# A change to a kernel

A Trainium2 kernel in raw Bass. Each change is traced through the code before it is run; then its result is given, and at the end why.

## The inputs

From the reference program:

~~~python
kernel_name = 'mk_gnn_ffn_d2_gnn_r16_6e0166'
~~~

The reference program's inputs, by name, type and shape:

~~~text
x: float32 [6250, 256]
src: int32 [100000]
dst: int32 [100000]
edge_attr_64: float32 [100000, 64]
edge_weight: float32 [100000]
L0_gnn_w_self: float32 [256, 256]
L0_gnn_w_neigh: float32 [256, 256]
L0_ffn_sW1: float32 [256, 256]
L0_ffn_sb1: float32 [256]
L0_ffn_sW2: float32 [256, 128]
L0_ffn_sb2: float32 [128]
L0_ffn_sW3: float32 [128, 256]
L0_ffn_sb3: float32 [256]
L0_ffn_eW1: float32 [4, 256, 128]
L0_ffn_eb1: float32 [4, 128]
L0_ffn_eW2: float32 [4, 128, 64]
L0_ffn_eb2: float32 [4, 64]
L0_ffn_eW3: float32 [4, 64, 256]
L0_ffn_eb3: float32 [4, 256]
L0_ffn_gW: float32 [256, 4]
L0_ffn_gb: float32 [4]
L1_gnn_u: float32 [64, 128]
L1_gnn_W1: float32 [448, 512]
L1_gnn_b1: float32 [512]
L1_gnn_W2: float32 [512, 256]
L1_gnn_b2: float32 [256]
L1_ffn_Wg: float32 [8, 256]
L1_ffn_bg: float32 [8]
L1_ffn_W1: float32 [8, 1024, 256]
L1_ffn_b1: float32 [8, 1024]
L1_ffn_W2: float32 [8, 256, 1024]
L1_ffn_b2: float32 [8, 256]
~~~

## The kernel

This version passes the check below. Parts that the changes do not touch are left out, as marked.

~~~python
import concourse.bass as bass
from concourse import mybir
from contextlib import ExitStack
import itertools
import math
P = 128
D = 256
N = 6250
NT = -(-N // P)
NP = NT * P
G = 7
NG = NT // G
# ... lines 13 to 17 left out
NB = NT + 1
# ... lines 19 to 30 left out
NI4 = -(-(-(-E // (P * RUN)) + NT - 1) // STEP4) * STEP4
# ... lines 32 to 41 left out
ITEMS4 = tuple((c1 - c0) // RUN + NT - 1 for c0, c1 in SEGMENTS)
# ... lines 43 to 46 left out
assert COUNT_ITS * SLOTS + 1 == NT + 1
assert COUNT_ITS * SLOTS + NT + 1 - SLOTS <= FIRST
NRANK = RANKS * (UNTIL - FIRST) // 8
assert NRANK >= NT + 1
# ... lines 51 to 54 left out
NX = 8
HX = 1024
# ... lines 57 to 92 left out
    def add(self, instruction):
        self.n += 1
        instruction.then_inc(self.sem, 1)
    def sync(self):
        self.engine.wait_ge(self.sem, self.base + self.n)
def wide(v, n):
    return v.unsqueeze(2).to_broadcast([P, v.shape[1], n])
# ... lines 100 to 112 left out
def build(nc, a, out):
# ... lines 114 to 122 left out
    with ctx:
# ... lines 124 to 129 left out
        psum = ctx.enter_context(nc.psum_tensor("psum", [P, 8, 512], f32))
# ... lines 131 to 134 left out
        xr = sb("xr", [P, NT, D])
        rstd = sb("rstd", [P, NT])
        nmr = sb("nmr", [P, NT])
# ... lines 138 to 141 left out
        arena = sb("arena", [P, ARENA])
# ... lines 143 to 175 left out
        def top_two(own, gt, g1, rev, n, k0=0, k1=G):
            t = slice(k0, k1)
            for v, o, eq, sc, key, src in (("v1", "o1", "eq", "sc", "k1", "g"), ("v2", "o2", "eq2", "sc2", "k2", "g2")):
# ... lines 179 to 185 left out
                own.add(nc.vector.tensor_tensor(gt[sc][:, t, :], gt[eq][:, t, :], rev[:, 0:n].unsqueeze(1).to_broadcast([P, k1 - k0, n]), ALU.mult))
# ... lines 187 to 191 left out
        def two_weights(own, g1, k0=0, k1=G):
# ... lines 193 to 200 left out
        if True:
# ... lines 202 to 236 left out
            ddif = sb("ddif", [P, NT], f32, ph)
            geq = sb("geq", [P, IJ, NT], f32, ph)
            prod = sb("prod", [P, IJ, NT], f32, ph)
# ... lines 240 to 270 left out
            with nc.Block() as block:
                @block.sync
                def _(sp):
# ... lines 274 to 291 left out
                    sp.dma_start(item_d.unsqueeze(0), row4_i[:, :, :]).then_inc(s_rst, 16)
# ... lines 293 to 351 left out
                def _(act):
# ... lines 353 to 376 left out
                    act.dma_start(xd_d[NX * CAP:NX * CAP + SPARE * P, :].rearrange("(r p) d -> p r d", p=P),
                                  zero[:, :].unsqueeze(1).to_broadcast([P, SPARE, ED])).then_inc(s_xdz, 16)
# ... lines 379 to 410 left out
                def _(dve):
# ... lines 412 to 431 left out
                    nc.vector.tensor_tensor(below[:, :, :], ends_f[:, :].unsqueeze(2).to_broadcast([EQ, 2 * EJ, NB]),
                                            thr[0:EQ, :].unsqueeze(1).to_broadcast([EQ, 2 * EJ, NB]), ALU.is_lt).then_inc(s_cum, 1)
                    for g in range(NG):
# ... lines 435 to 445 left out
                        if g == 3:
# ... lines 447 to 451 left out
                            nc.vector.scalar_tensor_tensor(it_src[:, :], src_p, float(NT), src_t, ALU.mult, ALU.add).then_inc(s_ec, 1)
# ... lines 453 to 477 left out
                    def item_tables(first, end):
# ... lines 479 to 481 left out
                        own.add(nc.vector.tensor_tensor(geq[:, :, :], iend[:, 0:NT].unsqueeze(1).to_broadcast([P, IJ, NT]),
                                                        item_f[:, :].unsqueeze(2).to_broadcast([P, IJ, NT]), ALU.is_le))
# ... lines 484 to 487 left out
                        own.add(nc.vector.tensor_tensor(ddif[:, :], dif[:, 1:NB], dif[:, 0:NT], ALU.subtract))
                        own.sync()
                        own.add(nc.vector.tensor_tensor(prod[:, :, :], geq[:, :, :],
                                                        ddif[:, :].unsqueeze(1).to_broadcast([P, IJ, NT]), ALU.mult))
# ... lines 492 to 500 left out
                    own.add(nc.vector.tensor_tensor(upto[:, :, :], item_f[:, :].unsqueeze(2).to_broadcast([P, IJ, NB]),
                                                    c0_i[:, 0:NB].unsqueeze(1).to_broadcast([P, IJ, NB]), ALU.subtract))
# ... lines 503 to 507 left out
                    own.add(nc.vector.tensor_tensor(upto[:, :, :], upto[:, :, :], ni[:, :].unsqueeze(1).to_broadcast([P, IJ, NB]), ALU.min))
# ... lines 509 to 536 left out
                    def onehots(i, u, run):
                        dve.wait_ge(s_mm, i + 1)
                        nc.vector.scalar_tensor_tensor(
                            hot[:, u, :, :], iota_p.unsqueeze(1).to_broadcast([P, RUN, P]), tile_b0[:, ds(i, 1)],
                            dst_c[:, ds((run - 1) * RUN, RUN)].unsqueeze(2).to_broadcast([P, RUN, P]), ALU.add, ALU.is_equal).then_inc(s_hot, 1)
# ... lines 542 to 615 left out
                def _(pe):
# ... lines 617 to 630 left out
                    for j in range(IJ):
                        nc.tensor.matmul(psum[:, 7, j * P:(j + 1) * P], tab[:, 0, j:j + 1].to_broadcast([P, P]), ident[:, :], start=True, stop=True)
# ... lines 633 to 671 left out
        s_hc5 = sem("l1_hidden")
# ... lines 673 to 679 left out
        gate_room = Room(arena, ARENA - (NT + 2) * NX, ARENA)
        logit2 = sb("logit2", [P, NT, NX], f32, gate_room)
        fgc = sb("fgc", [P, 2, NX], f32, gate_room)
        ph3 = Room(arena, NC + PARTS * SC * ER, ARENA - (NT + 2) * NX)
        if True:
# ... lines 685 to 698 left out
            xs = sb("xs", [P, G, D], f32, ph3)
            yr = sb("yr", [P, G, D], f32, ph3)
            tT = sb("tT", [P, 4, 4, P], f32, ph3)
            ss = sb("ss", [P, G], f32, ph3)
            nrm = sb("nrm", [P, G], f32, ph3)
            rn = sb("rn", [P, G], f32, ph3)
            ln = {n: sb("ln_" + n, s, f32, ph3) for n, s in
                  (("stats", [P, G, 6]), ("mv", [P, G, 2]), ("sd", [P, G]), ("rstd", [P, G]), ("nmr", [P, G]))}
            yT = sb("yT", [P, 2, G * P], f32, ph3)
            h2 = sb("h2", [P, 3, G * P], f32, ph3)
            fg = h2[:, 0, 0:2 * NX].rearrange("p (c e) -> p c e", c=2)
            rev_i = h2[:, 1, 0:8].bitcast(i32)
            gt = {n: sb("gt_" + n, [P, G, 4], f32, ph3) for n in ("l", "e", "g", "eq", "sc", "o1", "g2", "sc2", "o2")}
            gt["eq2"] = gt["eq"]
            g1 = {n: sb("g1_" + n, [P, G], f32, ph3) for n in ("m", "s", "r", "v1", "k1", "v2", "k2", "d", "x", "t", "w1", "w2")}
            cf = sb("cf", [P, G, 5], f32, ph3)
            cfT = sb("cfT", [5, G * P], f32, ph3)
            gw1 = sb("gw1", [P, 2, 4, P], f32, ph3)
            def nth(c, g):
                return len(CHAINS) * g + c
            def tiles_to(c, g):
                return G * g + c * len(CHAINS[0])
            def span(c):
                return slice(CHAINS[c][0], CHAINS[c][-1] + 1)
            def columns(c):
                return slice(CHAINS[c][0] * P, (CHAINS[c][-1] + 1) * P)
            def tile_of(c, bank, i):
                return psum[:, 4 * c + bank + i // 2, i % 2 * D:(i % 2 + 1) * D]
            def gate_part(c):
                return psum[:, 4 * c, 0:len(CHAINS[c]) * NX]
            gate_sums = psum[:, 3, 0:NX]
            aggT = sums[0:EA + 1, :, :]
            twice = sums[0:2 * EA, :, :]
            rows4 = spare[:, 0:STEP4 * RUN * ER].rearrange("p (u c f) -> p u c f", u=STEP4, c=RUN)
            tables = spare[:, STEP4 * RUN * ER:STEP4 * RUN * ER + 3 * NL].rearrange("p (n i) -> p n i", n=3)
            items4, tile_bi, tile_b = tables[0:2, 0, :].bitcast(i32), tables[:, 1, :].bitcast(i32), tables[:, 2, :]
            degrees = spare[0:NB, STEP4 * RUN * ER + 3 * NL:STEP4 * RUN * ER + 3 * NL + P]
            hot4 = h1[:, :, :].rearrange("p m n -> p (m n)")[:, 0:RING * RUN * P].rearrange("p (u c n) -> p u c n", u=RING, c=RUN)
            iota4 = psum[:, RING - 1, 0:P]
            def bank4(u):
                return u % RING if u % RING < RING - 1 else u % RING - HALF4
            def freed4(u):
                return u + 1 + HALF4 if bank4(u) == RING - 1 - HALF4 else u + 1
            LANDED = tuple(tuple(sum(16 * EACH for b in range(c1 // EACH) if b % TURNS == turn) for turn in range(TURNS)) for c0, c1 in SEGMENTS)
            weights = Room(arena, 0, ARENA)
            fw2 = sb("fw2", [P, NX, HX // P, D], f32, weights)
            fb1 = sb("fb1", [P, NX, HX // P], f32, weights)
            ph6 = Room(arena, weights.at, ARENA - (NT + 2) * NX)
            run0 = sb("run0", [P, NX], f32, ph6)
            run6 = sb("run6", [P, NX], f32, ph6)
            gw1e = spare[0:2 * EA, 3 * G * ED + D:3 * G * ED + D + 4 * P].rearrange("p (m n) -> p m n", m=4)
            u0 = sb("u0", [P, 1], f32, ph6)
            gb1 = sb("gb1", [P, 4], f32, ph6)
            hbias = sb("hbias", [P, 4], f32, ph6)
            gw2 = sb("gw2", [P, 4, D + NX], f32, ph6)
            gb2 = spare[:, 3 * G * ED:3 * G * ED + D]
            gb2c = sb("gb2c", [P, 2], f32, ph6)
            fbg = spare[:, 3 * G * ED + D + 4 * P + 0 * NX:3 * G * ED + D + 4 * P + 1 * NX]
            rev5 = spare[:, 3 * G * ED + D + 4 * P + 1 * NX:3 * G * ED + D + 4 * P + 2 * NX]
            rev5_i = spare[:, 3 * G * ED + D + 4 * P + 2 * NX:3 * G * ED + D + 4 * P + 3 * NX].bitcast(i32)
            spread = sb("spread", [P, G, P], f32, ph6)
            xs6 = spare[:, 0:3 * G * ED].rearrange("p (u k d) -> p u k d", u=3, k=G)
            token = sb("token", [P, NT], i32, ph6)
            hx5 = sb("hx5", [P, 4, G * P], f32, ph6)
            h5 = sb("h5", [P, 4, G * P], f32, ph6)
            gw1u = h5[:, :, 0:P]
            gw2T = h5[:, :, P:3 * P]
            ln6 = {n: sb("ln6_" + n, s, f32, ph6) for n, s in
                   (("stats", [P, G, 6]), ("mv", [P, G, 2]), ("sd", [P, G]), ("rstd", [P, G]), ("nmr", [P, G]), ("nil", [P, 4]))}
            gt5 = {n: sb("gt5_" + n, [P, G, NX], f32, ph6) for n in ("g", "eq", "sc", "o1", "g2", "eq2", "sc2", "o2")}
            both6 = sb("both6", [P, G, NX], f32, ph6)
            cnt6 = sb("cnt6", [P, NX], f32, ph6)
            bas6 = sb("bas6", [P, NX], f32, ph6)
            pos6 = sb("pos6", [P, G, NX], f32, ph6)
            sel6 = sb("sel6", [P, 2, G, NX], f32, ph6)
            pl6 = sb("pl6", [P, 2, G], f32, ph6)
            id6 = sb("id6", [P, 3, 2, G], i32, ph6)
            run_i = sb("run_i", [P, NX], i32, ph6)
            g5 = {n: sb("g5_" + n, [P, G], f32, ph6) for n in ("v1", "k1", "v2", "k2", "d", "x", "t", "w1", "w2")}
            off_i = sb("off_i", [1, NTAB], i32, ph6)
            part_i = spare[:, 3 * G * ED + D + 4 * P + 3 * NX:3 * G * ED + D + 4 * P + 4 * NX].bitcast(i32)
            s_c5 = sem("l1_constants")
            s_lgp = sem("gate_parts_in_psum")
            s_lge = sem("gate_parts_moved")
            s_own4 = sem("later_vector_own")
            s_one = sem("l1_onehot_ready")
            s_prd = sem("l1_products")
            s_add = sem("l1_added")
            s_row4 = [sem(f"l1_rows_loaded{u}") for u in range(STEP4)]
            s_deg = sem("l1_degrees_in_psum")
            s_deg_in = sem("l1_degrees_moved")
            s_w3 = sem("weights")
            s_own3 = sem("l0_vector_own")
            s_c3 = sem("l0_constants")
            s_xs = sem("l0_normalised")
            s_t1 = sem("l0_transposed")
            s_t1c = sem("l0_columns")
            s_gnn = sem("l0_gnn_products")
            s_ss = sem("l0_squares")
            s_nrm = sem("l0_norms")
            s_v3 = sem("l0_variance")
            s_sd3 = sem("l0_deviation")
            s_ln3 = sem("l0_rstd")
            s_y = sem("l0_ffn_rows")
            s_t2 = sem("l0_ffn_transposed")
            s_yT = sem("l0_ffn_columns")
            s_lg = sem("l0_logits")
            s_mx = sem("l0_shifted")
            s_ex = sem("l0_exponentials")
            s_df = sem("l0_gate_gap")
            s_ex2 = sem("l0_gate_ratio")
            s_cf = sem("l0_coefficients")
            s_h1 = sem("l0_hidden1_products")
            s_h1c = sem("l0_hidden1")
            s_h2 = sem("l0_hidden2_products")
            s_h2c = sem("l0_hidden2")
            s_cT = sem("l0_coefficients_transposed")
            s_cTc = sem("l0_coefficient_columns")
            s_gbr = sem("l0_gates_spread")
            s_h2g = sem("l0_hidden2_gated")
            s_y3 = sem("l0_ffn_products")
            s_x2 = sem("l0_rows_done")
            s_hxo = [sem(f"l1_part_out{c}") for c in range(len(CHAINS))]
            with nc.Block() as block:
                @block.sync
                def _(sp):
                    attr = a["attr"].rearrange("(p c) f -> p c f", p=P)
                    for dst, src in (
                        (gw1[:, :, :, :], a["g_W1"][0:D, :].rearrange("(c p) (m n) -> p c m n", p=P, n=P)),
                        (w_self[:, :, :], a["w_self"].rearrange("(c p) n -> p c n", p=P)),
                        (w_neigh[:, :, :], a["w_neigh"].rearrange("(c p) n -> p c n", p=P)),
                        (w1[:, :, 0:2, :], a["sW1"].rearrange("(c p) (m n) -> p c m n", p=P, n=P)),
                        (w2s[:, :, :], a["sW2"].rearrange("(c p) n -> p c n", p=P)),
# ... lines 832 to 835 left out
                        (b3[4:5, :], a["sb3"].unsqueeze(0)),
                        (gw[:, :, :], a["gW"].rearrange("(c p) n -> p c n", p=P)),
                        (fg[:, :, :], a["f_Wg"].rearrange("(c p) e -> p c e", p=P)),
                        (gb[:, :], a["gb"].unsqueeze(0)),
                        (b1[:, 0:2], a["sb1"].rearrange("(m p) -> p m", p=P)),
                        (b1[:, 2:6], a["eb1"].rearrange("e p -> p e")),
                        (b2[:, 0:1], a["sb2"].unsqueeze(1)),
# ... lines 843 to 856 left out
                    with nc.allow_non_contiguous_dma(reason="a few hundred biases"):
                        for dst, src in (
                            (gw1e[0:EA, :, :], a["g_W1"][D:D + EA, :].rearrange("p (m n) -> p m n", n=P)),
                            (gw1e[EA:2 * EA, :, :], a["g_W1"][D:D + EA, :].rearrange("p (m n) -> p m n", n=P)),
                            (gw1u, a["g_W1"][D + EA:D + EA + P, :].rearrange("p (m n) -> p m n", n=P)),
                            (u0[:, :], a["g_u"][0, :].unsqueeze(1)),
                            (gb1[:, :], a["g_b1"].rearrange("(m p) -> p m", p=P)),
                            (gw2[:, :, 0:D], a["g_W2"].rearrange("(m p) n -> p m n", p=P)),
                            (gw2T[:, 0:2, :], a["g_W2T"][0:P, :].rearrange("p (h n) -> p h n", h=2)),
                            (gw2T[:, 2:4, :], a["g_W2T"][P:D, :].rearrange("p (h n) -> p h n", h=2)),
                            (gb2[:, :], a["g_b2"].partition_broadcast(P)),
                            (gb2c[:, :], a["g_b2"].rearrange("(c p) -> p c", p=P)),
# ... lines 869 to 873 left out
                    sp.dma_start(degrees_d.unsqueeze(0), aggT[EA:EA + 1, :, :]).then_inc(s_deg_in, 16)
# ... lines 875 to 878 left out
                def _(pool):
# ... lines 880 to 906 left out
                    for g in range(NG):
                        x = xr[:, g * G:(g + 1) * G, :]
                        pool.tensor_tensor(x, x, gb2[:, :].unsqueeze(1).to_broadcast([P, G, D]), ALU.add).then_inc(s_c5, 1)
                @block.scalar
                def _(act):
# ... lines 912 to 1009 left out
                    act.wait_ge(s_t1, NT)
# ... lines 1011 to 1035 left out
                def _(pe):
# ... lines 1037 to 1132 left out
                    def part(c, g):
# ... lines 1134 to 1149 left out
                        for i, k in enumerate(CHAINS[c]):
                            for j in range(2):
                                last = nc.tensor.matmul(gate_part(c)[:, i * NX:(i + 1) * NX], yT[:, j, k * P:(k + 1) * P], fgc[:, j, :],
# ... lines 1153 to 1194 left out
                def _(dve):
# ... lines 1196 to 1288 left out
                    def gate_rows2(c, g):
                        dve.wait_ge(s_lgp, nth(c, g) + 2)
                        nc.vector.tensor_tensor(logit2[:, tiles(c, g), :], gate_part(c).rearrange("p (k e) -> p k e", e=NX),
# ... lines 1292 to 1294 left out
                    nc.vector.scalar_tensor_tensor(fgc[:, :, :], gate_sums.unsqueeze(1).to_broadcast([P, 2, NX]), -1.0 / D, fg[:, :, :],
# ... lines 1296 to 1342 left out
                    dve.wait_ge(s_t1, NT)
# ... lines 1344 to 1348 left out
                    def onehots(it, u):
                        dve.wait_ge(s_row4[u], it * 16 + 16)
                        dve.wait_ge(s_prd, STEP4 - RING + it * STEP4 + u + 1)
                        nc.vector.scalar_tensor_tensor(
                            hot4[:, u % RING, :, :], iota4.unsqueeze(1).to_broadcast([P, RUN, P]), tile_b[:, ds(it * STEP4 + u, 1)],
                            rows4[:, u, :, EA + 1:EA + 2].bitcast(i32).to_broadcast([P, RUN, P]), ALU.add, ALU.is_equal).then_inc(s_one, 1)
                    for u in range(HALF4):
                        onehots(0, u)
                    def add(it, u, tile):
                        dve.wait_ge(s_prd, STEP4 + it * STEP4 + u + 1)
                        dve.wait_ge(s_add, RING + it * STEP4 + u)
                        there = aggT[:, ds(tile, 1), :].squeeze(1)
                        nc.vector.tensor_tensor(there, there, psum[0:EA + 1, bank4(u), 0:P], ALU.add).then_inc(s_add, 1)
# ... lines 1362 to 1390 left out
        if True:
# ... lines 1392 to 1415 left out
            flat = h5[:, :, :].rearrange("p m n -> p (m n)")
# ... lines 1417 to 1445 left out
            s_u5 = sem("l1_global_product")
            s_hadd = sem("l1_parts_added")
# ... lines 1448 to 1450 left out
            s_gl6 = sem("moe_first_terms")
            s_df6 = sem("moe_gate_gap")
            s_ex6 = sem("moe_gate_ratio")
            with nc.Block() as block:
                @block.sync
                def _(sp):
                    for g in range(1, NG):
                        sp.dma_start(twice[EA:2 * EA, g * G:(g + 1) * G, :], twice[0:EA, g * G:(g + 1) * G, :]).then_inc(s_deg_in, 16)
                    def second_weights(e):
                        sp.dma_start(fw2[:, e, :, :], a["f_W2"][e].rearrange("(m p) n -> p m n", p=P)).then_inc(s_w7, 16)
# ... lines 1461 to 1486 left out
                    sp.wait_ge(s_o5, NT)
                    for u in range(2):
                        load_wide(u, u)
                    sp.wait_ge(s_x3, NT)
                    sp.dma_start(out["y"][(NT - G) * P:NP, :].rearrange("(t p) d -> p t d", p=P), xr[:, NT - G:NT, :]).then_inc(s_sum, 16)
# ... lines 1492 to 1527 left out
                def _(pool):
                    pool.iota(rev5_i[:, :], pattern=[[-1, NX]], base=NX, channel_multiplier=0).then_inc(s_c5, 1)
                    pool.iota(run_i[:, :], pattern=[[CAP, NX]], base=-1, channel_multiplier=0).then_inc(s_c5, 1)
                    pool.iota(token[:, :], pattern=[[P, NT]], base=0, channel_multiplier=1).then_inc(s_c5, 1)
# ... lines 1532 to 1605 left out
                def _(act):
# ... lines 1607 to 1615 left out
                    def hidden(g):
                        for q in range(8):
                            m, (c0, c1) = q % 4, HALVES[q // 4]
                            act.wait_ge(s_hadd, g * 8 + q + 1)
                            nc.scalar.activation(h5[:, m, c0:c1], h5[:, m, c0:c1], ACT.Relu,
                                                 bias=hbias[:, m:m + 1]).then_inc(s_hc5, 1)
# ... lines 1622 to 1634 left out
                    hidden(0)
                    act.wait_ge(s_t5, PHASES * 2 + 4)
                    node_rows(2)
                    for g in range(1, NG):
                        deviation(ln6, g - 1, s_v6, s_sd6)
                        gate_rows(g - 1)
                        hidden(g)
                        ratio(g - 1)
                        if g + 2 < NG:
                            act.wait_ge(s_t5, PHASES * 2 + (g + 1) * 2 + 2)
                            node_rows(g + 2)
                    deviation(ln6, NG - 1, s_v6, s_sd6)
                    gate_rows(NG - 1)
                    act.wait_ge(s_w7, 16 * (NX + 2))
                    act.wait_ge(s_tab, FIRST_TABLE)
                    act.wait_ge(s_sum, 16 * STORED)
                    act.sem_inc(s_yb, 1)
                    def wide_relu(j, e, m):
                        act.wait_ge(s_const, 1)
                        act.wait_ge(s_m1, j * M + m + 2)
                        for i in range(2):
                            nc.scalar.activation(wide_hT[:, m + i, :], psum[:, 1 + m // 2, i * W:(i + 1) * W], ACT.Relu,
                                                 bias=fb1[:, ds(e, 1), m + i]).then_inc(s_hta, 1)
                    def wide_weigh(j, u, e):
                        act.wait_ge(s_meta, j + 1)
                        for h in range(2):
                            act.wait_ge(s_const, 1)
                            act.wait_ge(s_yb, j * 2 + h + 2)
                            nc.scalar.activation(wide_y[:, u, h, :], wide_y[:, u, h, :], ACT.Copy,
                                                 scale=wide_meta[:, u, h, ds(e + 1, 1)]).then_inc(s_yw, 1)
                    def wide_block(j, u):
                        e = act.value_load(etab[0:1, ds(j, 1)], min_val=0, max_val=NX - 1)
                        wide_relu(j, e, 0)
                        if isinstance(j, int) and j == 0:
                            ratio(NG - 1)
                        wide_relu(j, e, 4)
                        wide_weigh(j, u, e)
                    for u in range(2):
                        wide_block(u, u)
                    with act.Fori(1, NFIRST // 2) as it:
                        for u in range(2):
                            wide_block(it * 2 + u, u)
                    act.wait_ge(s_tab, TABLES)
                    with act.Fori(NFIRST // 2, NWIDE // 2) as it:
                        for u in range(2):
                            wide_block(it * 2 + u, u)
                    def narrow(j, u):
                        e = act.value_load(etab[0:1, ds(j + NARROW, 1)], min_val=0, max_val=NX - 1)
                        for m in (0, 4):
                            act.wait_ge(s_const, 1)
                            act.wait_ge(s_m1, j * M + m + 2 + M * NWIDE)
                            for i in range(2):
                                nc.scalar.activation(hT[:, m + i, :], psum[:, 1 + m // 2, i * P:(i + 1) * P], ACT.Relu,
                                                     bias=fb1[:, ds(e, 1), m + i]).then_inc(s_hta, 1)
                        act.wait_ge(s_yb, j + 2 + ADDED)
                        act.wait_ge(s_const, 1)
                        act.wait_ge(s_meta, j + 1 + TURNED)
                        nc.scalar.activation(yb[:, u, :], yb[:, u, :], ACT.Copy, scale=meta[:, u, ds(e + 1, 1)]).then_inc(s_yw, 1)
                    with act.Fori(0, NBLK // 2) as it:
                        for u in range(2):
                            narrow(it * 2 + u, u)
                    narrow(NBLK - 1, 0)
                @block.tensor
# ... lines 1698 to 1711 stand in the diff
                            nc.tensor.matmul(psum[0:2 * EA, n, 0:c1 - c0], ones[:, 0:2 * EA], spread[:, c0 // P:c1 // P, :].rearrange("p k n -> p (k n)"),
                                             start=True, stop=True).then_inc(s_t5, 1)
                    def hidden(g):
                        pe.wait_ge(s_tc5, PHASES * 2 + g * 2 + 2)
                        pe.wait_ge(s_x3, g * G)
                        for q in range(8):
                            m, (c0, c1) = q % 4, HALVES[q // 4]
                            if q >= 4 and q % 2 == 0:
                                pe.wait_ge(s_hadd, g * 8 + q - 2)
                            low = EA * (q % 2) if g else 0
                            mean = twice[low:low + EA, ds(g * G + c0 // P, (c1 - c0) // P), :].rearrange("p k n -> p (k n)")
                            nc.tensor.matmul(psum[:, 4 + q % 4, 0:c1 - c0], gw1e[low:low + EA, m, :], mean, start=True, stop=True).then_inc(s_h5, 1)
                    def counts(g):
                        bank = 7 if g == NG - 1 else 3
                        pe.wait_ge(s_n7, g + 1)
                        nc.tensor.matmul(psum[:, bank, 0:NX], ones[:, :], cnt6[:, :], start=True, stop=True)
                        nc.tensor.matmul(psum[:, bank, NX:2 * NX], upper[:, :], cnt6[:, :], start=True, stop=True).then_inc(s_o7, 1)
                    def node(g, k):
                        if k in (0, 4):
                            pe.wait_ge(s_hc5, PHASES * 4 + g * 8 + k + 4)
                        if k == 0:
                            pe.wait_ge(s_hadd, g * 8 + 8)
                        if k >= 4:
                            pe.wait_ge(s_x3, g * G + k - 3)
# ... lines 1736 to 1745 stand in the diff
                        hidden(g)
                        if g + 1 < NG:
                            reciprocals(g + 1)
                        for k in range(G):
                            if k == 4:
                                counts(g - 1)
                            node(g, k)
                    pe.wait_ge(s_tab, FIRST_TABLE)
                    def expert(j):
                        return pe.value_load(etab[0:1, ds(j, 1)], min_val=0, max_val=NX - 1)
                    def wide_transpose(j, u, n):
                        pe.wait_ge(s_in[u], n)
                        if not isinstance(j, int):
                            pe.wait_ge(s_xc, j)
                        for c in range(2):
                            for h in range(2):
                                last = nc.tensor.transpose(psum[:, 0, c * W + h * P:c * W + (h + 1) * P],
                                                           wide_x[:, u, h, c * P:(c + 1) * P], ident[:, :])
                        last.then_inc(s_xt, 1)
                    wide_transpose(0, 0, 32)
                    pe.wait_ge(s_w7, 16 * (NX + 2))
                    pe.wait_ge(s_pl7, NG - 1)
                    def wide_block(j, u, n):
                        e = expert(j)
                        pe.wait_ge(s_xc, j + 1)
                        for m in range(M):
                            for c in range(2):
                                last = nc.tensor.matmul(psum[:, 1 + m // 2, m % 2 * W:(m % 2 + 1) * W],
                                                        wide_w[:, u, c, m * P:(m + 1) * P], wide_xT[:, c, :],
                                                        start=c == 0, stop=c == 1)
                            last.then_inc(s_m1, 1)
                        wide_transpose(j + 1, 1 - u, n)
                        if isinstance(j, int) and j == 0:
                            counts(NG - 1)
                        for h in range(2):
                            for m in range(M):
                                if h == 0 and m % 2 == 0:
                                    pe.wait_ge((s_hta, s_htd)[m // 2 % 2], j * (M // 2) + m // 4 * 2 + 2)
                                if h == 0 and m == 0:
                                    pe.wait_ge(s_yb, j * 2 + 1)
                                last = nc.tensor.matmul(psum[:, 5 + h, 0:D], wide_hT[:, m, h * P:(h + 1) * P],
                                                        fw2[:, ds(e, 1), m, :].squeeze(1), start=m == 0, stop=m == M - 1)
                            last.then_inc(s_m2, 1)
                    for u in range(2):
                        wide_block(u, u, 32 + u * 32)
                    with pe.Fori(1, NFIRST // 2) as it:
                        for u in range(2):
                            wide_block(it * 2 + u, u, it * 32 + 32 + u * 32)
                    pe.wait_ge(s_tab, TABLES)
                    with pe.Fori(NFIRST // 2, NWIDE // 2) as it:
                        for u in range(2):
                            wide_block(it * 2 + u, u, it * 32 + 32 + u * 32)
                    def transpose_x(j, u, n):
                        pe.wait_ge(s_in[u], n + LOADED)
                        pe.wait_ge(s_xc, j + TURNED)
                        for c in range(2):
                            last = nc.tensor.transpose(psum[:, 0, c * P:(c + 1) * P], xb[:, u, c * P:(c + 1) * P], ident[:, :])
                        last.then_inc(s_xt, 1)
                    def hidden(j, u, n):
                        pe.wait_ge(s_xc, j + 1 + TURNED)
                        pe.wait_ge(s_wn[u], n)
                        for m in range(M):
                            for c in range(2):
                                last = nc.tensor.matmul(psum[:, 1 + m // 2, m % 2 * P:(m % 2 + 1) * P],
                                                        wide_w[:, u, c, m * P:(m + 1) * P], xbT[:, u, c, :], start=c == 0, stop=c == 1)
                            last.then_inc(s_m1, 1)
                    def rows(j, u, e):
                        for m in range(M):
                            if m % 2 == 0:
                                pe.wait_ge((s_hta, s_htd)[m // 2 % 2], j * (M // 2) + m // 4 * 2 + 2 + HALF_M)
                            if m == 0:
                                pe.wait_ge(s_yb, j + ADDED)
                            last = nc.tensor.matmul(psum[:, 5 + u, 0:D], hT[:, m, :], fw2[:, ds(e, 1), m, :].squeeze(1), start=m == 0, stop=m == M - 1)
                        last.then_inc(s_m2, 1)
                    transpose_x(0, 0, 16)
                    with pe.Fori(0, NBLK // 2) as it:
                        for u in range(2):
                            j = it * 2 + u
                            now = expert(j + NARROW)
                            hidden(j, u, it * 16 + 16)
                            transpose_x(j + 1, 1 - u, it * 16 + 16 + u * 16)
                            rows(j, u, now)
                    now = expert(NBLK - 1 + NARROW)
                    hidden(NBLK - 1, 0, NBLK // 2 * 16 + 16)
                    rows(NBLK - 1, 0, now)
                @block.vector
                def _(dve):
                    own = Chain(dve, s_own5)
                    dve.wait_ge(s_c5, NG + 6)
                    own.add(nc.vector.tensor_copy(rev5[:, :], rev5_i[:, :]))
# ... lines 1836 to 1846 stand in the diff
                            if g == 1:
                                dve.wait_ge(s_deg_in, 32 + 16 * (NG - 1))
                            high = 2 * EA if g else EA
                            mean = twice[0:high, ds(g * G + c0 // P, (c1 - c0) // P), :]
                            nc.vector.tensor_tensor(mean, mean, psum[0:high, n, 0:c1 - c0].rearrange("p (k n) -> p k n", n=P), ALU.mult).then_inc(s_tc5, 1)
                    def add_parts(g):
                        dve.wait_ge(s_hx, g * 16 + 16)
                        for q in range(8):
                            m, (c0, c1) = q % 4, HALVES[q // 4]
                            dve.wait_ge(s_h5, PHASES * 4 + g * 8 + q + 1)
                            nc.vector.tensor_tensor(h5[:, m, c0:c1], psum[:, 4 + q % 4, 0:c1 - c0], hx5[:, m, c0:c1], ALU.add).then_inc(s_hadd, 1)
                    def statistics(g, k):
                        dve.wait_ge(s_x3, g * G + k + 1)
                        last = nc.vector.bn_stats(ln6["stats"][:, k, :], xr[:, ds(g * G + k, 1), :].squeeze(1))
                        if k == G - 1:
                            own.add(last)
                    def node_sums(g, ks):
                        for k in ks:
                            dve.wait_ge(s_o5, g * G + k + 1)
                            own.add(nc.vector.tensor_tensor(gt5["g"][:, k, :], psum[:, 4 + k % 4, D:D + NX], logit2[:, g * G + k, :], ALU.add))
                            x = xr[:, ds(g * G + k, 1), :].squeeze(1)
                            nc.vector.tensor_tensor(x, psum[:, 4 + k % 4, 0:D], x, ALU.add).then_inc(s_x3, 1)
                            if k:
                                statistics(g, k - 1)
                            if k == G - 1:
                                statistics(g, k)
                    def deviations(g):
                        own.sync()
                        for k in range(G):
                            last = nc.vector.bn_aggr(ln6["mv"][:, k, :], ln6["stats"][:, k, :])
                        last.then_inc(s_v6, 1)
                        dve.wait_ge(s_sd6, PHASES + g + 1)
                        own.add(nc.vector.reciprocal(ln6["rstd"][:, :], ln6["sd"][:, :]))
                        own.sync()
                        nc.vector.scalar_tensor_tensor(ln6["nmr"][:, :], ln6["mv"][:, :, 0], -1.0, ln6["rstd"][:, :],
                                                       ALU.mult, ALU.mult).then_inc(s_ln6, 1)
                    def gates(g):
                        own.add(nc.vector.tensor_tensor(gt5["g"][:, :, :], gt5["g"][:, :, :], wide(ln6["rstd"][:, :], NX), ALU.mult))
                        own.sync()
                        own.add(nc.vector.tensor_tensor(gt5["g"][:, :, :], gt5["g"][:, :, :], fbg[:, :].unsqueeze(1).to_broadcast([P, G, NX]), ALU.add))
                        own.sync()
                        top_two(own, gt5, g5, rev5, NX)
                        nc.vector.tensor_tensor(g5["d"][:, :], g5["v2"][:, :], g5["v1"][:, :], ALU.subtract).then_inc(s_df6, 1)
                        dve.wait_ge(s_ex6, g + 1)
                        two_weights(own, g5)
                        own.add(nc.vector.tensor_copy(xs6[:, g % 3, :, D].bitcast(i32), token[:, ds(g * G, G)]))
                        own.add(nc.vector.tensor_tensor(gt5["sc"][:, :, :], gt5["o1"][:, :, :], wide(g5["w1"][:, :], NX), ALU.mult))
                        own.add(nc.vector.tensor_tensor(gt5["sc2"][:, :, :], gt5["o2"][:, :, :], wide(g5["w2"][:, :], NX), ALU.mult))
                        own.add(nc.vector.tensor_tensor(both6[:, :, :], gt5["o1"][:, :, :], gt5["o2"][:, :, :], ALU.add))
                        own.sync()
                        nc.vector.tensor_reduce(cnt6[:, :], both6[:, :, :].rearrange("p t e -> p e t"), AX.X, ALU.add).then_inc(s_n7, 1)
                        own.add(nc.vector.tensor_tensor(xs6[:, g % 3, :, D + 1:ED], gt5["sc"][:, :, :], gt5["sc2"][:, :, :], ALU.add))
                    def places(g):
                        dve.wait_ge(s_o7, g + 1)
                        own.add(nc.vector.tensor_tensor(bas6[:, :], psum[:, 7 if g == NG - 1 else 3, NX:2 * NX], run6[:, :], ALU.add))
                        own.sync()
                        own.add(nc.vector.tensor_tensor(run6[:, :], psum[:, 7 if g == NG - 1 else 3, 0:NX], run6[:, :], ALU.add))
                        for e in range(NX):
                            own.add(nc.vector.tensor_tensor_scan(pos6[:, :, e], both6[:, :, e], both6[:, :, e], bas6[:, e:e + 1], ALU.add, ALU.bypass))
                        own.sync()
                        for n, of in enumerate(("o1", "o2")):
                            own.add(nc.vector.tensor_tensor(sel6[:, n, :, :], gt5[of][:, :, :], pos6[:, :, :], ALU.mult))
                        own.sync()
                        for n in range(2):
                            own.add(nc.vector.tensor_reduce(pl6[:, n, :], sel6[:, n, :, :], AX.X, ALU.add))
                        own.sync()
                        nc.vector.tensor_copy(id6[:, g % 3, :, :], pl6[:, :, :]).then_inc(s_pl7, 1)
                        own.sync()
# ... lines 1915 to 1920 stand in the diff
                        own.add(nc.vector.tensor_scalar(nb_s[:, :], nb_i[:, :], 8, None, ALU.arith_shift_right))
                        own.sync()
                        own.add(nc.vector.tensor_copy(more8[:, :], nb_s[:, :]))
                        own.sync()
                        if start is not None:
                            own.add(nc.vector.scalar_tensor_tensor(more8[:, :], start[:, 0:NX], -1.0 / W, more8[:, :], ALU.mult, ALU.add))
                            own.sync()
                        own.add(nc.vector.tensor_tensor_scan(jump8[:, k, :], more8[:, :], more8[:, :], 0.0, ALU.add, ALU.bypass))
                        own.sync()
                        own.add(nc.vector.tensor_scalar(end8[:, k, 1:NX + 1], jump8[:, k, :], float(limit), float(W), ALU.min, ALU.mult))
                        own.sync()
                        own.add(nc.vector.tensor_tensor(full, end8[:, k, 1:NX + 1], end8[:, k, 0:NX], ALU.subtract))
                    def expert_rows(k, a0, a1):
                        own.add(nc.vector.tensor_tensor(ge8[:, a0:a1, :], end8[0:1, k, 1:NX + 1].unsqueeze(1).to_broadcast([1, a1 - a0, NX]),
                                                        off_f[:, a0:a1].unsqueeze(2).to_broadcast([1, a1 - a0, NX]), ALU.is_le))
                        own.sync()
                        own.add(nc.vector.tensor_reduce(row_b[:, a0:a1], ge8[:, a0:a1, 0:NX - 1], AX.X, ALU.add))
                        own.sync()
                        own.add(nc.vector.tensor_copy(etab[:, a0:a1], row_b[:, a0:a1]))
                        own.add(nc.vector.tensor_tensor(ge8[:, a0:a1, :], ge8[:, a0:a1, :],
                                                        jump8[0:1, k, :].unsqueeze(1).to_broadcast([1, a1 - a0, NX]), ALU.mult))
                        own.sync()
                        own.add(nc.vector.tensor_reduce(row_b[:, a0:a1], ge8[:, a0:a1, :], AX.X, ALU.add))
                        own.sync()
                    def places_of(a0, a1):
                        own.add(nc.vector.tensor_tensor(row_b[:, a0:a1], off_f[:, a0:a1], row_b[:, a0:a1], ALU.add))
                        own.sync()
                        own.add(nc.vector.tensor_copy(rtab[:, a0:a1], row_b[:, a0:a1]))
                        own.sync()
                        dve.sem_inc(s_tab, 1)
                    def early_counts():
                        own.add(nc.vector.tensor_tensor(early8[:, :], run6[:, :], run0[:, :], ALU.subtract))
                    def first_table():
                        own.sync()
                        own.add(nc.vector.tensor_copy(nb_i[:, :], early8[:, :]))
                        own.add(nc.vector.tensor_copy(off_f[:, :], off_i[:, :]))
                        own.add(nc.vector.memset(end8[:, :, 0:1], 0.0))
                        own.add(nc.vector.memset(used8[:, NX:NX + 1], 0.0))
                        own.sync()
                        blocks_of(0, 0, NFIRST, used8[:, 0:NX], None, NFIRST)
                        own.sync()
                        own.add(nc.vector.tensor_scalar(jump8[:, 0, :], used8[:, 0:NX], -1.0, float(CAP), ALU.mult, ALU.add))
                        own.sync()
                        expert_rows(0, 0, NFIRST)
                        places_of(0, NFIRST)
                    def fillers():
                        nc.vector.memset(zero8[:, 0:D], 0.0).then_inc(s_n7, 1)
                        nc.vector.memset(zero8[:, D + 1:ED], 0.0).then_inc(s_n7, 1)
                        own.add(nc.vector.tensor_scalar(part_f[:, :], part_i[:, :], 1.0, None, ALU.add))
                        own.add(nc.vector.tensor_tensor(nb_f[:, :], run6[:, :], run0[:, :], ALU.subtract))
                        own.sync()
                        own.add(nc.vector.tensor_tensor(pad_f[:, :], part_f[:, :], run6[:, :], ALU.add))
                        own.add(nc.vector.tensor_copy(nb_i[:, :], nb_f[:, :]))
                        own.sync()
                        nc.vector.tensor_copy(pad_i[:, :], pad_f[:, :]).then_inc(s_pl7, 1)
                    def other_tables():
                        b0, c0 = NFIRST, NWIDE + 2
                        own.sync()
                        blocks_of(0, b0, c0, early8[:, :], used8, NWIDE - NFIRST)
                        own.add(nc.vector.tensor_tensor(jump8[:, 0, :], used8[:, 1:NX + 1], used8[:, 0:NX], ALU.subtract))
                        own.add(nc.vector.tensor_scalar(off_f[:, b0:c0], off_f[:, b0:c0], float(-NFIRST * W), None, ALU.add))
                        own.sync()
                        own.add(nc.vector.scalar_tensor_tensor(jump8[:, 0, :], jump8[:, 0, :], float(CAP), early8[:, :], ALU.add, ALU.subtract))
# ... lines 1984 to 2089 left out
def kernel(**inputs):
# ... lines 2091 to 2095 left out
    arrays = {
        "x": _np.pad(given["x"], ((0, NP - N), (0, 0))).reshape(NT, P, D).transpose(1, 0, 2),
# ... lines 2098 to 2128 left out
~~~

## The check

Each version is built for the chip and then run in the instruction-level simulator with its race detector on. The run must end, and the outputs must be finite and agree with the reference within bounds. A version can fail by a data race, a semaphore race, a deadlock, NaN or inf, wrong values, a read of memory that it has not written, or a refusal by the build. The simulator fills memory that was never written with NaN and refuses most reads of bytes that still belong to an earlier tile.

## Change 1, to the kernel above

~~~diff
--- before.py
+++ after.py
@@ -1698,14 +1698,16 @@
                 def _(pe):
                     pe.wait_ge(s_w3, 16 * (19 + 11))
                     for m in range(4):
-                        last = nc.tensor.matmul(psum[:, 0, m:m + 1], gw1u[:, m, :], u0[:, :], start=True, stop=True)
-                    for m in range(4):
+                        last = nc.tensor.matmul(psum[:, 2, m:m + 1], gw1u[:, m, :], u0[:, :], start=True, stop=True)
+                    last.then_inc(s_u5, 1)
+                    def gate_columns():
+                        for m in range(4):
+                            for c in range(2):
+                                nc.tensor.matmul(psum[:, 3, m * NX:(m + 1) * NX], gw2T[:, 2 * c + m // 2, m % 2 * P:(m % 2 + 1) * P], fgc[:, c, :],
+                                                 start=c == 0, stop=c == 1)
                         for c in range(2):
-                            last = nc.tensor.matmul(psum[:, 0, (m + 1) * NX:(m + 2) * NX], gw2T[:, 2 * c + m // 2, m % 2 * P:(m % 2 + 1) * P], fgc[:, c, :],
-                                                    start=c == 0, stop=c == 1)
-                    for c in range(2):
-                        last = nc.tensor.matmul(psum[:, 0, 5 * NX:6 * NX], gb2c[:, c:c + 1].to_broadcast([P, P]), fgc[:, c, :], start=c == 0, stop=c == 1)
-                    last.then_inc(s_u5, 1)
+                            last = nc.tensor.matmul(psum[:, 3, 4 * NX:5 * NX], gb2c[:, c:c + 1].to_broadcast([P, P]), fgc[:, c, :], start=c == 0, stop=c == 1)
+                        last.then_inc(s_u5, 1)
                     def reciprocals(g):
                         pe.wait_ge(s_a5, PHASES + g + 1)
                         for n, (c0, c1) in enumerate(HALVES):
@@ -1736,10 +1738,11 @@
                         for m in range(4):
                             last = nc.tensor.matmul(psum[:, 4 + k % 4, 0:D + NX], h5[:, m, k * P:(k + 1) * P], gw2[:, m, :], start=m == 0, stop=m == 3)
                         last.then_inc(s_o5, 1)
-                    pe.wait_ge(s_gl6, 1)
                     reciprocals(0)
                     hidden(0)
+                    gate_columns()
                     reciprocals(1)
+                    pe.wait_ge(s_gl6, 1)
                     for k in range(G):
                         node(0, k)
                     for g in range(1, NG):
@@ -1836,11 +1839,7 @@
                     own.add(nc.vector.tensor_copy(run0[:, :], run_i[:, :]))
                     own.add(nc.vector.tensor_copy(run6[:, :], run_i[:, :]))
                     dve.wait_ge(s_u5, 1)
-                    nc.vector.tensor_tensor(hbias[:, :], psum[:, 0, 0:4], gb1[:, :], ALU.add)
-                    nc.vector.tensor_copy(gw2[:, :, D:D + NX], psum[:, 0, NX:5 * NX].rearrange("p (m e) -> p m e", e=NX))
-                    nc.vector.tensor_tensor(logit2[:, :, :], logit2[:, :, :], psum[:, 0, 5 * NX:6 * NX].unsqueeze(1).to_broadcast([P, NT, NX]),
-                                            ALU.add).then_inc(s_gl6, 1)
-                    dve.wait_ge(s_gl6, 1)
+                    own.add(nc.vector.tensor_tensor(hbias[:, :], psum[:, 2, 0:4], gb1[:, :], ALU.add))
                     def node_columns(g):
                         for n, (c0, c1) in enumerate(HALVES):
                             dve.wait_ge(s_t5, PHASES * 2 + g * 2 + n + 1)
@@ -1915,6 +1914,10 @@
                     own.sync()
                     node_columns(0)
                     add_parts(0)
+                    dve.wait_ge(s_u5, 2)
+                    own.add(nc.vector.tensor_tensor(logit2[:, :, :], logit2[:, :, :], psum[:, 3, 4 * NX:5 * NX].unsqueeze(1).to_broadcast([P, NT, NX]), ALU.add))
+                    nc.vector.tensor_copy(gw2[:, :, D:D + NX], psum[:, 3, 0:4 * NX].rearrange("p (m e) -> p m e", e=NX)).then_inc(s_gl6, 1)
+                    own.sync()
                     node_columns(1)
                     node_sums(0, range(G))
                     def blocks_of(k, a0, a1, full, start, limit):
~~~

### Trace

1. Diff, in order.
 - PE head: the four `gw1u` by `u0` products move from bank 0 to bank 2 columns 0:4, and `s_u5` rises to 1 after them. The `gw2T` and `gb2c` products become `gate_columns()`, targeting bank 3 columns 0:5*NX and ending in a second `s_u5` increment.
 - PE main: `pe.wait_ge(s_gl6, 1)` moves from before `reciprocals(0)` to after `reciprocals(1)`. `gate_columns()` sits between `hidden(0)` and `reciprocals(1)`.
 - DVE head: only `hbias` is computed, from bank 2, through `own.add`. The `gw2` copy, the `logit2` add and the `dve.wait_ge(s_gl6, 1)` leave.
 - DVE main: after `add_parts(0)`, `dve.wait_ge(s_u5, 2)`, then the `logit2` add, the `gw2` copy with `s_gl6`, and `own.sync()`.

2. Does `hbias` still complete before its readers? ACT `hidden(0)` uses `bias=hbias[:, m:m + 1]` after `act.wait_ge(s_hadd, q + 1)`. Those increments come from `add_parts(0)`, and the printed `own.sync()` before `node_columns(0)` waits for every `own.add`, the `hbias` one included. That path is closed.

3. Banks. `reciprocals` writes bank n, 0 or 1, at `psum[0:2 * EA, n, 0:c1 - c0]`. `hidden` writes banks 4 to 7 and `node` banks 4 + k % 4. `counts` uses bank 3, or 7 for the last g.
 Bank 2 holds only the `hbias` product and is read after `s_u5` reaches 1. Bank 3 holds 5*8 = 40 columns, inside 512.
 Could `counts(0)` overwrite bank 3 before DVE reads it? `counts(0)` waits for `s_n7` at 1, raised in `gates(0)`, which follows on DVE after `own.sync()` and the `s_gl6` increment. PE itself also holds at `pe.wait_ge(s_gl6, 1)` before any node, and the `logit2` add and the `gw2` copy issue in order on the strict FIFO of VectorE. No bank is shared wrongly.

4. Accumulation flags in bank 3. Each group is opened with `start=c == 0` and closed at c = 1 before the next group opens, for m = 0..3 and then the fifth. The Trainium skill's PSUM page says a `first_mm` clears bits and not data, so finished groups keep their sums. Fine.

5. Operands of `gate_columns()`. `fgc` lives in `gate_room`, above the end of `ph6`, so it is still intact. `gb2c` has its own place in `ph6`. `gw2T` is different: `gw2T = h5[:, :, P:3 * P]`, a view of `h5`. It was loaded in the previous block, under `s_w3`. Who writes `h5` before the moved read?

6. `add_parts(0)` on DVE, q = 0..7: `nc.vector.tensor_tensor(h5[:, m, c0:c1], psum[:, 4 + q % 4, ...], hx5[...], ALU.add)`, with `m, (c0, c1) = q % 4, HALVES[q // 4]`. The definition of `HALVES` is left out. Two halves cover G*P = 896 columns, each at most 512 fp32 because each fills one bank, so the first half spans at least 896 - 512 = 384 = 3*P columns. Assuming the halves go in column order, as the `c0 // P` slices suggest, q = 0..3 write columns 0 to at least 384 for m = 0..3. That covers all of `h5[:, :, 128:384]`, which is the whole of `gw2T`.

7. When do those writes land relative to `gate_columns()`? Each waits for `s_h5` at PHASES*4 + q + 1, raised by PE in `hidden(0)`. PE in `hidden(0)`: q = 0..3 issue; at q = 4, `pe.wait_ge(s_hadd, 2)`; at q = 6, `pe.wait_ge(s_hadd, 4)`. With g = 0, `s_hadd` at 4 means that DVE has finished q = 0..3. `gate_columns()` follows q = 7 on PE. So the weights are already gone when the matmuls read them: they find the layer's hidden parts instead. This is certain on every schedule.
 In the old order the `gw2T` products preceded `s_u5`, and `pe.wait_ge(s_gl6, 1)` came before `hidden(0)`, so the scratch was used up before `h5` was rewritten.

8. Is the same region also written without order? ACT `hidden(0)` runs in place: `nc.scalar.activation(h5[:, m, c0:c1], h5[:, m, c0:c1], ACT.Relu, ...)` after `s_hadd` at q + 1. For q = 0..3 it writes the same columns 128:384.
 PE's only waits before `gate_columns()` are on `s_tc5`, `s_x3` at 0, `s_hadd` and the `s_a5` of `reciprocals(0)`. The first PE wait on `s_hc5` is in `node(0, 0)`, after `gate_columns()`. In the other direction, ACT's printed `s_hadd` wait says nothing about PE finishing the `gw2T` reads.
 ACT lines 1622 to 1634, before `hidden(0)`, are left out. No printed line joins these accesses. ACT's write and PE's read of `h5` are thus unordered, and close in time: ACT processes q = 0..3 while PE goes through q = 4..7 and straight on.

9. Does DVE race too? Its q = 0..3 writes are ordered before the read by `s_hadd` at 4. Its q = 4..7 writes start at column 384 or later, outside `gw2T`. There only the values suffer.

10. Deadlock? DVE waits for `s_u5` at 2 after all eight adds. PE needs `s_hadd` up to 4 in `hidden(0)`, then raises `s_u5`, and reaches `s_gl6` after `reciprocals(1)`, whose `s_a5` side is partly left out. ACT's `s_t5` wait of PHASES*2 + 4 is met by `reciprocals(1)`. No cycle appears in the printed lines.

11. Weighing. Overwritten `gw2T` puts wrong numbers in `gw2[:, :, D:D + NX]`, so the gate logits and routing would be wrong at the end. The unordered pair, ACT's Relu writes to `h5` against PE's `gw2T` reads, arises during the run with the race detector on, so it should be reported before any comparison. The forecast is a data race on `h5`, with wrong values as the alternative if the hidden ACT lines order the pair.

Verdict before the run: it fails with a data race (chance of passing: 3 in 100).

### Result

The version failed with a data race.

~~~text
RaceCondition: Single-core race (core 0)
READ(arena) without proper synchronization with prior op WRITE(arena) which is Activation instruction #1944, but this READ is only synchronized with Activation instructions through #1936.
Prior Instruction I-17198 : ACT Activation wait:S[l1_parts_added]>=1 out=[dt.float32@arena_set+22060:[[27160, 128], [1, 512]]] in=[dt.float32@arena_set+22060:[[27160, 128], [1, 512]], dt.float32@arena_set+16469:[[27160, 128], [1, 1]], 1, 0] func=ActivationFunctionType.Relu  update:S[l1_hidden]++1
Current Instruction I-18136 :  PE Matmult out=[dt.float32@psum_set+1536:[[4096, 128], [1, 8]]] in=[dt.float32@arena_set+27144:[[27160, 128], [1, 8]], dt.float32@arena_set+22188:[[27160, 128], [1, 128]]] start_tensor_calc=True stop_tensor_calc=False tile_size=(128, 128) tile_position=(0, 0) 
~~~

## Trying a fix

Step 8 found this pair. I-17198 is ACT's Relu for q = 0, on `h5` columns 0:512 from 22060; I-18136 is PE's first `gw2T` read at 22188, column 128, into bank 3 (1536). Step 7's overwrite remains too, so with `gw2T` kept in `h5`, `gate_columns()` goes before `hidden(0)`.

~~~diff
--- before.py
+++ after.py
@@ -1740,6 +1740,6 @@
                         last.then_inc(s_o5, 1)
                     reciprocals(0)
+                    gate_columns()
                     hidden(0)
-                    gate_columns()
                     reciprocals(1)
                     pe.wait_ge(s_gl6, 1)
~~~

DVE writes `h5` only after `s_h5` from `hidden(0)`, whose matmuls now follow every `gw2T` read on PE, and ACT's Relu follows `s_hadd`. Both the race and the overwritten weights go. Bank 3 stays free until `counts(0)`, and `s_u5` still reaches 2 without any wait on DVE's later work. The remaining risk is a left-out line that relied on the old `s_gl6` waits, or a second fault hidden behind this one. Chance of passing: 90 in 100.

The patched version passed the check.

The pass confirms that the reads of `gw2T` are ordered before the writes to `h5` and that the outputs agree; the patched version was not run on a chip. The patch cures the fault. It gives up one part of the change, the place of `gate_columns()` after `hidden(0)`. The second `s_u5` increment, the later `s_gl6` wait and the split DVE work remain.

## Why change 1 failed

The deciding rule, that a read of scratch must complete before another engine reuses its bytes, is in the code's semaphores and the message. Before the change, the `gw2T` reads preceded the `s_u5` increment, which DVE awaited before `add_parts(0)`, and `s_hadd` then released ACT.

A chip would be harmed (not run): whatever the Relu timing, the scratch no longer held the weights, so the products would be wrong.

The trace in hindsight. The forecast was right. Steps 6 to 8 decided it, and step 8 named the pair in the message. Step 8 is false in "PE's only waits before `gate_columns()` are on `s_tc5`, `s_x3` at 0, `s_hadd` and the `s_a5`": the PE also begins with `pe.wait_ge(s_w3, 16 * (19 + 11))`, a weight load count that does not order the Relu. Step 3's "Bank 2 holds only the `hbias` product" is true only of the early part: `wide_block` later writes it through `psum[:, 1 + m // 2, ...]`. The message settles step 6's doubt about `HALVES`: the first half is 512 columns, so it covers 128:384. It also shows that the ACT lines left out before `hidden(0)` gave no protection.

To carry over. When a matmul is moved later, expand each operand name to the buffer it views, and check every engine that writes that buffer between the old place and the new one, both for an ordering wait and for whether the data still exists.
